# A change to a kernel

A Trainium2 kernel in Tile for eight cores. Each change is traced through the code before it is run; then its result is given, and at the end why.

## The inputs

From the reference program:

~~~python
kernel_name = 'mk_metaformer_d1_conv_nchw384_r2_16ce35'
~~~

The reference program's inputs, by name, type and shape, before any split over the cores:

~~~text
x: bfloat16 [16, 192, 32, 32]
L0_conv_temperature: bfloat16 [8, 1, 1]
L0_conv_qkv_w: bfloat16 [576, 192]
L0_conv_qkv_b: bfloat16 [576]
L0_conv_proj_w: bfloat16 [192, 192]
L0_conv_proj_b: bfloat16 [192]
L0_ffn_gate_w: bfloat16 [192, 4]
L0_ffn_gate_b: bfloat16 [4]
L0_ffn_w1: bfloat16 [4, 192, 768]
L0_ffn_b1: bfloat16 [4, 768]
L0_ffn_w2: bfloat16 [4, 768, 192]
L0_ffn_b2: bfloat16 [4, 192]
~~~

## The kernel

This version passes the check below. Parts that the changes do not touch are left out, as marked.

~~~python
import math
from concourse import bass, mybir
from concourse.masks import make_identity
BF = mybir.dt.bfloat16
F32 = mybir.dt.float32
I32 = mybir.dt.int32
ACT = mybir.ActivationFunctionType
OP = mybir.AluOpType
AX = mybir.AxisListType
ET = mybir.EngineType
def input_shard_spec():
    return {"x": (("core_a", "core_b", "hbm"), None, None, None)}
def kernel(tc, ins, outs):
    nc = tc.nc
    out = outs[0]
    x = ins["x"]
    p = "L0_conv_"
    f = "L0_ffn_"
    PE, DVE, SC, POOL, SP = nc.tensor, nc.vector, nc.scalar, nc.gpsimd, nc.sync
    with (
        tc.sbuf_pool(name="const", bufs=1) as cp,
        tc.sbuf_pool(name="work", bufs=2) as wk,
        tc.sbuf_pool(name="small", bufs=4) as sm,
        tc.sbuf_pool(name="probs", bufs=6) as pp,
        tc.psum_pool(name="ps_s", bufs=3) as ps_s,
        tc.psum_pool(name="ps_o", bufs=1) as ps_o,
        tc.psum_pool(name="ps_m", bufs=1) as ps_m,
        tc.manual_schedule(engines={ET.PE, ET.Activation, ET.DVE, ET.Pool}),
    ):
        SC.preload_act_table(ACT.Abs_reciprocal_sqrt)
        xs = [cp.tile([96, 2, 1024], BF, name=f"x{b}") for b in range(2)]
        xv = [x[b].rearrange("(t p) h w -> p t (h w)", p=96) for b in range(2)]
        wq = cp.tile([96, 6, 192], BF, name="wq")
# ... lines 34 to 38 left out
        braw = cp.tile([128, 2], BF, name="braw")
        DVE.memset(braw[:], 0.0)
        traw = cp.tile([128, 1], BF, name="traw")
# ... lines 42 to 48 left out
        temp1 = cp.tile([128, 8], BF, name="temp1")
# ... lines 50 to 53 left out
        qkvb = cp.tile([128, 384], BF, name="qkvb")
        SP.dma_start(out=qkvb[:], in_=ins[p + "qkv_b"][0:384].unsqueeze(0).broadcast_to([128, 384]))
        SP.dma_start(out=xs[1][:], in_=xv[1])
        wp = cp.tile([96, 2, 192], BF, name="wp")
        SP.dma_start(out=wp[:], in_=ins[p + "proj_w"].rearrange("(t p) c -> p t c", p=96))
        ident = cp.tile([128, 128], BF, name="ident")
        wTp = cp.tile([96, 2, 2, 4, 32], BF, name="wTp")
        blk = cp.tile([128, 128], BF, name="blk")
        ones = cp.tile([96, 96], BF, name="ones")
        eps6 = cp.tile([96, 1], F32, name="eps6")
        make_identity(nc, ident[:])
        DVE.memset(ones[:], 1.0)
        DVE.memset(eps6[:], 1e-6)
        DVE.memset(wTp[:], 0.0)
        POOL.memset(blk[:], 0.0)
        for h in range(4):
            POOL.memset(blk[32 * h : 32 * h + 24, 32 * h : 32 * h + 32], 1.0)
        id24 = ident[:].rearrange("p (h d) -> p h d", d=32)[:, :, 24:25]
        POOL.tensor_copy(blk[:].rearrange("p (h d) -> p h d", d=32)[:, :, 24:25], id24)
        state = {"due": 0, "set": [], "more": 0, "bank": "m", "open": False, "sent": -1}
        def mis(shape, dt, name):
            if state["bank"] == "s":
                return ps_s.tile(shape, dt, name=name, tag="s")
            return ps_m.tile(shape, dt, name=name, tag="m")
        def rsqrt(dst, src, shape, tag):
            y0 = sm.tile(shape, F32, name="y0", tag=tag + "y0", bufs=1)
            a = sm.tile(shape, F32, name="ra", tag=tag + "ra", bufs=1)
            y1 = sm.tile(shape, F32, name="y1", tag=tag + "y1", bufs=1)
            def guess():
                DVE.tensor_scalar(y0[:].bitcast(I32), src.bitcast(I32), -0.5, float(0x5F3759DF), OP.mult, OP.add)
            def it(cur, nxt):
                DVE.scalar_tensor_tensor(a[:], cur, -0.5, cur, OP.mult, OP.mult)
                DVE.tensor_tensor(a[:], a[:], src, OP.mult)
                DVE.scalar_tensor_tensor(nxt, a[:], 1.5, cur, OP.add, OP.mult)
            return [lambda: (guess(), it(y0[:], y1[:])), lambda: it(y1[:], dst)]
        warm = cp.tile([128, 512], BF, name="warm")
        DVE.memset(warm[:], 0.0)
        wps = ps_o.tile([128, 512], F32, name="wps", tag="o")
        for i in range(8):
            PE.matmul(wps[:], warm[:, 0:128], warm[:], start=i == 0, stop=i == 7)
        def busy(n):
            for _ in range(n):
                PE.matmul(wps[:], warm[:, 0:128], warm[:], start=True, stop=True)
        wsum = sm.tile([96, 6], F32, name="wsum", bufs=1)
        wmean = sm.tile([96, 6], F32, name="wmean", bufs=1)
        wc = cp.tile([96, 6, 192], BF, name="wc")
        wT = cp.tile([96, 2, 576], BF, name="wT")
        def centre(ts, t0, n):
            DVE.tensor_reduce(wsum[:, t0 : t0 + n], wq[:, t0 : t0 + n, :], AX.X, OP.add)
            DVE.tensor_scalar(wmean[:, t0 : t0 + n], wsum[:, t0 : t0 + n], 1.0 / 192, None, OP.mult)
            for t in ts:
                DVE.tensor_scalar(wc[:, t, :], wq[:, t, :], wmean[:, t : t + 1], None, OP.subtract)
        centre((0, 2), 0, 4)
        psA = ps_m.tile([96, 2, 2, 96], BF, name="psA", tag="m")
        for cc in range(2):
            for i, t in enumerate((0, 2)):
                PE.transpose(psA[:, cc, i, :], wc[:, t, cc * 96 : (cc + 1) * 96], ident[0:96, 0:96])
        xsq = cp.tile([96, 2, 1024], BF, name="xsq0", tag="hT1")
        xn = cp.tile([96, 2, 1024], BF, name="xn", tag="hT0")
# ... lines 113 to 115 left out
        for cc in range(2):
# ... lines 117 to 119 left out
        for hf in range(2):
            sl = slice(hf * 512, hf * 512 + 512)
            s = ps_s.tile([96, 2, 512], F32, name="lnps", tag="s")
            for i, src in enumerate((xs[0], xsq)):
                for cc in range(2):
                    PE.matmul(s[:, i, :], ones[:], src[:, cc, sl], start=cc == 0, stop=cc == 1)
            st0.append(s)
        busy(10)
        m2 = [wk.tile([96, 512], F32, name="m2", tag="uqb") for _ in range(2)]
        var = [wk.tile([96, 512], F32, name="var", tag="urn") for _ in range(2)]
        rstd0 = [wk.tile([96, 512], BF, name="rstd0", tag="osb") for _ in range(2)]
        m24 = cp.tile([128, 1], F32, name="m24")
        DVE.tensor_reduce(m24[:], id24, AX.XY, OP.add)
        tv = cp.tile([128, 1], F32, name="tv")
        DVE.tensor_copy(tv[:], traw[:])
        bv2 = cp.tile([128, 2], F32, name="bv2")
        DVE.tensor_copy(bv2[:], braw[:])
        na = cp.tile([128, 1], F32, name="na")
        DVE.scalar_tensor_tensor(na[:], tv[:], -1.0, tv[:], OP.mult, OP.min)
        tm = cp.tile([128, 1], F32, name="tm")
        DVE.tensor_scalar(tm[:], tv[:], -1.0, 1.0, OP.mult, OP.add)
        bqo = cp.tile([128, 1], F32, name="bqo")
        bsq = cp.tile([128, 2], F32, name="bsq")
        tq = cp.tile([128, 1], F32, name="tq")
# ... lines 144 to 146 left out
        tempf = cp.tile([128, 8], F32, name="tempf")
        DVE.tensor_copy(tempf[:], temp1[:])
        tabs = cp.tile([128, 8], F32, name="tabs")
        DVE.scalar_tensor_tensor(tabs[:], tempf[:], -1.0, tempf[:], OP.mult, OP.max)
        tneg = cp.tile([128, 8], F32, name="tneg")
        DVE.tensor_scalar(tneg[:], tabs[:], -1.0, None, OP.mult)
        tflag = cp.tile([1, 2], F32, name="tflag")
        DVE.tensor_reduce(tflag[:, 0:1], tabs[0:1, :], AX.X, OP.max)
        tflagi = cp.tile([1, 1], I32, name="tflagi")
# ... lines 156 to 163 left out
        m24n = cp.tile([128, 1], F32, name="m24n")
# ... lines 165 to 179 left out
        qkT = [cp.tile([128, 4, 1024], BF, name=f"qkT{b}") for b in range(2)]
        def unit_a(w, hf):
            sl = slice(hf * 512, hf * 512 + 512)
            s = ps_s.tile([128, 2, 512], F32, name="un", tag="s")
# ... lines 184 to 191 left out
            sq = wk.tile([128, 512], BF, name="usq", tag="usq")
            SC.activation(sq[:], s[:, 0, :], ACT.Square, bias=bsq[:, w : w + 1])
            qb = wk.tile([128, 512], F32, name="uqb", tag="uqb")
# ... lines 195 to 199 left out
        def unit_b(w, hf, u):
            s, sq, qb = u
            sl = slice(hf * 512, hf * 512 + 512)
            PE.matmul(s[:, 1, :], blk[:], sq[:], start=True, stop=True)
            rn = wk.tile([128, 512], F32, name="urn", tag="urn")
            SC.activation(rn[:], s[:, 1, :], ACT.Abs_reciprocal_sqrt)
            DVE.scalar_tensor_tensor(qkT[0][:, 2 * w, sl], rn[:], 1e12, qb[:], OP.min, OP.mult)
        def wt_prep(ts, dst):
            ps = ps_m.tile([96, 2, 2, 96], BF, name="wps", tag="m")
            for cc in range(2):
                for i, t in enumerate(ts):
                    PE.transpose(ps[:, cc, i, :], wc[:, t, cc * 96 : (cc + 1) * 96], ident[0:96, 0:96])
            for cc in range(2):
                DVE.tensor_copy(dst(cc), ps[:, cc, :, :])
# ... lines 214 to 229 left out
        va = [cp.tile([128, 8, 8, 32], BF, name=f"va{b}") for b in range(2)]
# ... lines 231 to 233 left out
        qkn = cp.tile([128, 8, 4, 4, 32], BF, name="qkn")
        POOL.memset(qkn[:, :, :, :, 24:32], 0.0)
        POOL.memset(qkn[:, :, 2:4, :, 24:25], 1.0)
        sel4 = cp.tile([128, 4], BF, name="sel4")
        POOL.tensor_copy(sel4[:].unsqueeze(2), id24)
        gwa = cp.tile([128, 4], BF, name="gwa")
        gwb = cp.tile([128, 4], BF, name="gwb")
        gwr = cp.tile([128, 4], BF, name="gwr")
# ... lines 242 to 245 left out
        w1x = cp.tile([128, 3, 4, 3, 128], BF, name="w1x")
        wrow = cp.tile([128, 4, 768], BF, name="wrow", tag="every0")
# ... lines 248 to 261 left out
        pb = cp.tile([128, 192], BF, name="pb")
        POOL.memset(pb[:], 0.0)
        SP.dma_start(out=pb[24:25, :], in_=ins[p + "proj_b"][:].unsqueeze(0))
        bv = cp.tile([128, 2, 128], BF, name="bv")
# ... lines 266 to 272 left out
        w2 = cp.tile([128, 4, 6, 192], BF, name="w2")
        for e in range(4):
            SP.dma_start(out=w2[:, e, :, :], in_=ins[f + "w2"][e].rearrange("(k p) c -> p k c", p=128))
        b2b = cp.tile([16, 4, 192], BF, name="b2b")
# ... lines 277 to 279 left out
        aT = [cp.tile([128, 2, 512], BF, name=f"aT{k}") for k in range(2)]
        yt = cp.tile([128, 4, 384], BF, name="yt")
        POOL.memset(yt[:, :, 319:320], 1.0)
        POOL.memset(yt[:, :, 383:384], 1.0)
        yT = [cp.tile([128, 3, 512], BF, name="yT0")]
        x1 = [cp.tile([128, 4, 192], F32, name=f"x1_{k}", tag=f"x1_{k % 3}") for k in range(4)]
        hT = {}
        gat = [cp.tile([128, 4, 4], F32, name=f"gat{k}") for k in range(4)]
        pw = cp.tile([128, 2, 192], BF, name="pw")
        gws = {}
        def prep_wt(ts, g):
            def go():
                for t in ts:
                    if t % 2:
                        DVE.tensor_scalar(wc[:, t, :], wq[:, t, :], wmean[:, t : t + 1], None, OP.subtract)
                ps = mis([96, 2, 2, 96], BF, "wps")
                for cc in range(2):
                    for i, t in enumerate(ts):
                        PE.transpose(ps[:, cc, i, :], wc[:, t, cc * 96 : (cc + 1) * 96], ident[0:96, 0:96])
                for cc in range(2):
                    dst = wT[:, cc, 0:384].rearrange("p (w g o) -> p w g o", w=2, g=2)[:, :, g, :]
                    DVE.tensor_copy(dst, ps[:, cc, :, :])
            return go
        def prep_offsets():
            for t in range(8):
                POOL.tensor_copy(qkn[:, t, 0:2, :, 24], tneg[:].rearrange("p (g h) -> p g h", g=2))
        def prep_proj():
            wpp = cp.tile([96, 2, 8, 32], BF, name="wpp")
# ... lines 308 to 318 left out
        def prep_bias():
            ps = mis([128, 192], F32, "wps")
            for g in range(2):
                PE.matmul(ps[:], bv[:, g, :], pw[:, g, :], start=g == 0, stop=g == 1)
            t = sm.tile([128, 192], F32, name="pbt", bufs=1)
            DVE.tensor_tensor(t[:], ps[:], pb[:], OP.add)
            DVE.tensor_tensor(pw[:, 0, :], pw[:, 0, :], t[:], OP.add)
        def prep_w1(e, u, i, eng):
            wr = wrow[:, e, :].rearrange("p (j u q) -> p u j q", u=2, q=128)
            sl = slice(64 * u, 64 * u + (63 if i == 2 else 64))
            eng.tensor_tensor(w1x[sl, i, e, :, :], w1x[sl, i, e, :, :], wr[sl, u, :, :], OP.subtract)
        def prep_gates():
            ga = sm.tile([128, 4], F32, name="ga", bufs=1)
            DVE.tensor_tensor(ga[:], gwa[:], gwr[:], OP.subtract)
            hi = cp.tile([128, 4], BF, name="gahi")
            DVE.tensor_copy(hi[:], ga[:])
            lo = cp.tile([128, 4], BF, name="galo")
            DVE.tensor_tensor(lo[:], ga[:], hi[:], OP.subtract)
            gb = sm.tile([64, 4], F32, name="gb", bufs=1)
            DVE.tensor_tensor(gb[:], gwb[0:64, :], gwr[0:64, :], OP.subtract)
            bb = cp.tile([128, 4], BF, name="gbb")
            DVE.memset(bb[:], 0.0)
            DVE.tensor_copy(bb[0:64, :], gb[:])
            gl = cp.tile([64, 4], BF, name="gblo")
# ... lines 343 to 345 left out
            zr = cp.tile([1, 4], BF, name="gbz")
# ... lines 347 to 349 left out
        class Qk:
            def __init__(self, b):
                self.b = b
                self.qk = cp.tile([128, 8, 4, 96], BF, name=f"qk{b}", tag="qk")
                self.n2 = cp.tile([128, 4, 8, 4], F32, name=f"n2{b}", tag="n2")
                self.rn = cp.tile([128, 4, 8, 4], F32, name=f"rn{b}", tag="rn")
                self.rstd = cp.tile([128, 8], F32, name=f"rstd{b}", tag="rstd")
                self.red = []
            def square(self):
                self.x2 = cp.tile([96, 2, 1024], BF, name=f"xsq{self.b}", tag="hT1")
                for h in range(2):
                    sl = slice(h * 512, (h + 1) * 512)
                    POOL.tensor_tensor(self.x2[:, :, sl], xs[1][:, :, sl], xs[1][:, :, sl], OP.mult)
            def stats(self):
                ps = mis([128, 8, 4], F32, "stps")
                for t in range(8):
                    sl = slice(t * 128, (t + 1) * 128)
                    for cc in range(2):
                        PE.matmul(ps[:, t, 0:2], xs[1][:, cc, sl], ones[:, 0:2], start=cc == 0, stop=cc == 1)
                    for cc in range(2):
                        PE.matmul(ps[:, t, 2:4], self.x2[:, cc, sl], ones[:, 0:2], start=cc == 0, stop=cc == 1)
                self.st = sm.tile([128, 8, 4], F32, name="stsb", bufs=1)
                DVE.tensor_copy(self.st[:], ps[:])
            def stats_items(self):
                v2 = sm.tile([128, 8], F32, name="v2")
                def go():
                    mu = sm.tile([128, 8], F32, name="mu")
                    DVE.tensor_scalar(mu[:], self.st[:, :, 0], 1.0 / 192, None, OP.mult)
                    mu2 = sm.tile([128, 8], F32, name="mu2")
                    DVE.tensor_tensor(mu2[:], mu[:], mu[:], OP.mult)
                    vr = sm.tile([128, 8], F32, name="vr")
                    DVE.scalar_tensor_tensor(vr[:], self.st[:, :, 2], 1.0 / 192, mu2[:], OP.mult, OP.subtract)
                    DVE.tensor_scalar(v2[:], vr[:], 0.0, 1e-6, OP.max, OP.add)
                return [go] + rsqrt(self.rstd[:], v2[:], [128, 8], "st")
            def part(self, ts, runs, gs):
                src = xn if self.b == 0 else xs[1]
                n, nt = len(range(4)[gs]), len(ts)
                ps = mis([128, nt, n, 96], F32, "qkps")
                for j, t in enumerate(ts):
                    sl = slice(t * 128, (t + 1) * 128)
                    i = 0
                    for g0, ng in runs:
                        for cc in range(2):
                            PE.matmul(
                                ps[:, j, i : i + ng, :],
                                src[:, cc, sl],
                                wT[:, cc, g0 * 96 : (g0 + ng) * 96],
                                start=cc == 0,
# ... lines 398 to 401 left out
                for j, t in enumerate(ts):
                    dst = self.qk[:, t, gs, :]
                    if self.b == 0:
                        DVE.tensor_tensor(dst, ps[:, j, :, :], bias, OP.add)
                    else:
                        DVE.scalar_tensor_tensor(
                            dst, ps[:, j, :, :], self.rstd[:, t : t + 1], bias, OP.mult, OP.add
                        )
                    sqt = wk.tile([128, n, 96], BF, name="sqt", tag="sqt", bufs=4)
                    DVE.tensor_tensor(sqt[:], dst, dst, OP.mult)
                    self.red.append((t, gs, sqt))
            def reduce(self, left=0):
                while len(self.red) > left:
                    t, gs, sqt = self.red.pop(0)
                    DVE.tensor_reduce(
                        self.n2[:, gs, t, :], sqt[:].rearrange("p g (h d) -> p g h d", d=24), AX.X, OP.add
                    )
            def norm_items(self, gs):
                n = len(range(4)[gs])
                nn = sm.tile([128, n, 8, 4], F32, name="nn", tag=f"nn{n}", bufs=1)
                rs = self.rs = sm.tile([128, n, 8, 4], F32, name="rs", tag=f"rs{n}", bufs=1)
                def floor():
                    self.reduce()
                    DVE.tensor_scalar(nn[:], self.n2[:, gs, :, :], 1e-24, None, OP.max)
                def fin():
                    for i, g in enumerate(range(4)[gs]):
                        if g < 2:
                            tb = tempf[:, 4 * g : 4 * g + 4].unsqueeze(1).broadcast_to([128, 8, 4])
                            DVE.tensor_tensor(rs[:, i, :, :], rs[:, i, :, :], tb, OP.mult)
                return [floor] + rsqrt(rs[:], nn[:], [128, n, 8, 4], f"nr{n}") + [fin]
            def scale(self, t, gs, eng):
                for i, g in enumerate(range(4)[gs]):
                    eng.tensor_tensor(
                        qkn[:, t, g, :, 0:24],
                        self.qk[:, t, g, :].rearrange("p (h d) -> p h d", d=24),
                        self.rs[:, i, t, :].unsqueeze(2).broadcast_to([128, 4, 24]),
                        OP.mult,
                    )
            def trans(self, j, gs):
                n = len(range(4)[gs])
                ps = mis([128, n, 512], BF, "tps")
                for i, g in enumerate(range(4)[gs]):
                    for t in range(4):
                        PE.transpose(
                            ps[:, i, t * 128 : (t + 1) * 128],
                            qkn[:, j * 4 + t, g, :, :].rearrange("p h d -> p (h d)"),
                            ident[:],
                        )
                DVE.tensor_copy(qkT[self.b][:, gs, j * 512 : (j + 1) * 512], ps[:])
# ... lines 451 to 465 left out
            def job(self, runs, gs, trs, per):
                n = len(range(4)[gs])
                its = []
                for t in range(0, 8, per):
                    def go(ts=tuple(range(t, t + per))):
                        self.part(ts, runs, gs)
                        self.reduce(2)
# ... lines 473 to 487 left out
        mx = cp.tile([128, 8, 8], F32, name="mx")
        mxb = cp.tile([128, 8, 8], BF, name="mxb")
        def fallback(b, gs, nts):
            with tc.If(flag != 0):
                for g in gs:
                    for hh in range(4):
                        h = 4 * g + hh
                        r = slice(32 * hh, 32 * hh + 24)
                        for nt in nts:
                            ps = ps_s.tile([128, 2, 512], F32, name="mps", tag="s")
# ... lines 498 to 507 left out
                for g in gs:
                    for nt in nts:
                        sl = slice(nt * 128, (nt + 1) * 128)
                        em = wk.tile([128, 4, 32], BF, name="emx", tag="usq")
                        DVE.memset(em[:], 0.0)
                        DVE.tensor_copy(em[:, :, 24], mxb[:, 4 * g : 4 * g + 4, nt])
                        ps = ps_s.tile([128, 128], F32, name="eps", tag="s")
# ... lines 515 to 519 left out
        qs = {key: [] for key in ("v0", "prep", "tr", "norm", "proj", "gate", "stat", "part", "v", "ffn2")}
        end = {key: 0.0 for key in qs}
        fs = {"T": 0.0, "D": 0.0, "cols": 0, "tol": 0.2}
        KEEP = (800, 800)
        def dve(us):
            us *= 1.0 if now_seq[0] < 4 else 0.8
            fs["D"] = max(fs["D"], fs["T"]) + us
            return fs["D"]
        def head(key):
            lst = qs[key]
            return lst[0] if lst and end[key] + lst[0][1] <= fs["T"] + fs["tol"] else None
        def run(key):
            c, gap, fn, us = qs[key].pop(0)
            if us:
                end[key] = dve(us)
            fn()
        def free_items(ahead=1.0):
            for key in qs:
                while head(key) and head(key)[0] == 0 and (fs["D"] - fs["T"] < ahead or head(key)[3] == 0):
                    run(key)
        def pick(keys=None):
            for key in keys or qs:
                it = head(key)
                if it and it[0]:
                    fs["cols"] += it[0]
                    run(key)
                    return True
            return False
        def slot(two=False, base=0.9, least=1.9, keys=None):
            fs["cols"] = 0
            if back:
                back.pop(0)()
            pick(keys)
            if two:
                state["bank"] = "s"
                pick()
                state["bank"] = "m"
            free_items(1.6 if now_seq[0] < 4 else 2.8)
            fs["T"] += max(least, base + fs["cols"] / 1700)
        def keep(dst):
            while fs["cols"] < KEEP[now_seq[0] < 4]:
                n = min(512, KEEP[now_seq[0] < 4] - fs["cols"])
                PE.matmul(dst[:, 0:n], warm[:, 0:128], warm[:, 0:n], start=True, stop=True, skip_group_check=True)
                fs["cols"] += n
        def burn(n):
            ps = ps_s.tile([128, 512], F32, name="dps", tag="s")
            for _ in range(n):
                PE.matmul(ps[:], warm[:, 0:128], warm[:], start=True, stop=True, skip_group_check=True)
        banks_all = ["m", "s", "s", "s"]
        def wide(n=1, keys=None):
            for _ in range(n):
                banks_all.append(banks_all.pop(0))
                state["bank"] = banks_all[-1]
                fs["cols"] = 0
                if now_seq[0] > 3:
                    fs["tol"] = 0.1
                    free_items(2.0)
                if not pick(keys):
                    fs["T"] += 0.3
                state["bank"] = "m"
                if now_seq[0] < 4:
                    free_items(2.0)
                else:
                    fs["tol"] = 0.9
                fs["T"] += fs["cols"] / 1700
        def left(keys):
            return [it for key in keys for it in qs[key] if it[0]]
        def finish(keys):
            while any(qs[key] for key in keys):
                wide(1, keys)
        def pv(st, mt, pts):
# ... lines 591 to 603 left out
            if mt + w == 8:
                osb = wk.tile([128, 512], BF, name="osb", tag="osb")
                DVE.tensor_copy(osb[:, 0:n], o[:, 0:n])
                done(osb)
        def flush(n=1):
            while pend and n:
                pv(*pend.pop(0))
                n -= 1
        def quad(b, blk, g, mt, st):
# ... lines 613 to 615 left out
            tiles = [ps_s.tile([128, 2, 512], F32, name="s", tag="s") for _ in range(2)]
            keep(tiles[0][:, 0, :])
            for u in range(4 // nt):
                for j in range(2):
                    for hp in (1, 0):
                        r = slice(32 * (2 * hp + j), 32 * (2 * hp + j) + 25)
                        PE.matmul(
                            tiles[hp][:, j, u * n : u * n + n],
                            qkT[b][r, 2 + g, (mt + u) * 128 : (mt + u + 1) * 128],
                            qkT[b][r, g, q0 : q0 + n],
                            start=True,
                            stop=True,
                            skip_group_check=True,
                        )
            pts = []
            for hp in range(2):
                pt = pp.tile([128, 2, 512], BF, name="pt", tag="pt")
                SC.activation(pt[:], tiles[hp][:], ACT.Exp)
                pts.append(pt)
            two = len(left(("norm", "proj", "gate", "ffn2"))) > 2 and now_seq[0] >= 4
            if state["due"]:
                two = len(left(state["set"])) + state["more"] > state["due"]
                state["due"] -= 1
            if len(pend) >= 2:
                flush()
            if mt == 0:
                st[3] = ps_o.tile([128, 512], F32, name="o", tag="o")
            pend.append((st, mt, pts))
            slot(two)
        def norm_items(blk, g, osb):
            s_, t0, nt = blk
            n, c0 = nt * 128, t0 * 128
            cell = {}
            def den():
                ps = mis([128, 4 * nt], F32, "dnps")
                for nt_ in range(nt):
                    PE.matmul(
                        ps[:, nt_ * 4 : nt_ * 4 + 4],
                        osb[:, nt_ * 128 : (nt_ + 1) * 128],
                        sel4[:],
                        start=True,
                        stop=True,
                    )
                r = sm.tile([128, 16], F32, name="rden")
                DVE.reciprocal(r[:, 0 : 4 * nt], ps[:])
                rb = cell["r"] = wk.tile([128, 16, 32], BF, name="rdenb", tag="rdenb")
                DVE.tensor_copy(
                    rb[:, 0 : 4 * nt, :], r[:, 0 : 4 * nt].unsqueeze(2).broadcast_to([128, 4 * nt, 32])
                )
            def mul():
                ps = mis([128, n], F32, "bcps")
                for t in range(nt):
                    PE.matmul(
                        ps[:, t * 128 : (t + 1) * 128],
                        cell["r"][:, t * 4 : t * 4 + 4, :].rearrange("p h d -> p (h d)"),
                        ident[:],
                        start=True,
                        stop=True,
                    )
                DVE.tensor_tensor(aT[s_ % 2][:, g, c0 : c0 + n], osb[:, 0:n], ps[:], OP.mult)
            return [(100, 0.1, den, 0.55), (128 * nt, 0.1, mul, 0.15 * nt)]
        def proj_items(blk):
            s_, t0, nt = blk
            b, nh = s_ // 2, s_ % 2
            id_ = f"{s_}{t0}"
            mv = cp.tile([128, nt, 2], F32, name=f"mv{id_}", tag=f"mv{nt}")
            rs = cp.tile([128, nt], F32, name=f"rsn{id_}", tag=f"rsn{nt}")
            a, y, xr = aT[s_ % 2], yt, x1[s_]
            def proj(t):
                ps = mis([128, 2, 192], F32, "pps")
                for j in range(2):
                    c0 = (t0 + t + j) * 128
                    sl = slice(c0, c0 + 128)
                    xl = slice(nh * 512 + c0, nh * 512 + c0 + 128)
                    for g in range(2):
                        PE.matmul(
                            ps[:, j, :], a[:, g, sl], pw[:, g, :], start=g == 0, stop=False, skip_group_check=True
                        )
                    for cc in range(2):
                        PE.matmul(
                            ps[:, j, cc * 96 : (cc + 1) * 96],
                            xs[b][:, cc, xl],
                            ident[0:96, 0:96],
                            start=False,
                            stop=cc == 1,
                            skip_group_check=True,
                        )
                DVE.tensor_copy(xr[:, t0 + t : t0 + t + 2, :], ps[:])
                for j in range(2):
                    st = sm.tile([128, 6], F32, name="st")
                    DVE.bn_stats(st[:], ps[:, j, :])
                    DVE.bn_aggr(mv[:, t + j, :], st[:])
            ve = sm.tile([128, nt], F32, name="ve", tag=f"ve{nt}")
            def var_eps():
                DVE.tensor_scalar(ve[:], mv[:, :, 1], 1e-5, None, OP.add)
            def norm(t):
                for c0, d0, n in ((0, 0, 128), (128, 256, 63)):
                    DVE.tensor_scalar(
                        y[:, t0 + t, d0 : d0 + n],
                        xr[:, t0 + t, c0 : c0 + n],
                        mv[:, t, 0:1],
                        rs[:, t : t + 1],
                        OP.subtract,
                        OP.mult,
                    )
            def dup(t):
                t2 = slice(t0 + t, t0 + t + 2)
                POOL.tensor_copy(y[:, t2, 128:192], y[:, t2, 64:128])
                POOL.tensor_copy(y[:, t2, 192:256], y[:, t2, 0:64])
                POOL.tensor_copy(y[:, t2, 320:383], y[:, t2, 256:319])
            def tr(c0, n):
                ps = mis([128, n, nt * 128], BF, "trps")
                for cc in range(n):
                    for t in range(nt):
                        PE.transpose(
                            ps[:, cc, t * 128 : (t + 1) * 128],
                            y[:, t0 + t, (c0 + cc) * 128 : (c0 + cc + 1) * 128],
                            ident[:],
                        )
                DVE.tensor_copy(yT[s_ % 2][:, c0 : c0 + n, t0 * 128 : (t0 + nt) * 128], ps[:])
# ... lines 736 to 747 left out
        def gate_items(blk):
# ... lines 749 to 752 left out
            def tmp(shape, name):
                return sm.tile(shape, F32, name=name, tag=f"{name}{nt}", bufs=2)
            def gates():
                ps = mis(b3, F32, "gps")
                for t in range(nt):
                    sl = slice((t0 + t) * 128, (t0 + t + 1) * 128)
                    PE.matmul(ps[:, t, :], yT[s_ % 2][:, 0, sl], gws["a"][:], start=True, stop=False)
                    PE.matmul(ps[:, t, :], yT[s_ % 2][:, 0, sl], gws["al"][:], start=False, stop=False)
                    PE.matmul(ps[:, t, :], yT[s_ % 2][:, 2, sl], gws["b"][:], start=False, stop=True)
                gs = cell["s"] = tmp(b3, "gs")
                DVE.tensor_copy(gs[:], ps[:])
            def g1():
                gs = cell["s"]
                m1 = tmp([128, nt], "m1")
                DVE.tensor_reduce(m1[:], gs[:], AX.X, OP.max)
                sc = cell["c"] = tmp(b3, "sc")
                DVE.tensor_tensor(sc[:], gs[:], m1[:].unsqueeze(2).broadcast_to(b3), OP.subtract)
            def tanh():
                th = cell["th"] = tmp(b3, "th")
                SC.activation(th[:], cell["c"][:], ACT.Tanh, scale=0.5)
            def ex():
                th = cell["th"]
                a = tmp(b3, "exa")
                DVE.tensor_scalar(a[:], th[:], -1.0, 1.0, OP.mult, OP.add)
                r = tmp(b3, "exr")
                DVE.reciprocal(r[:], a[:])
                e = cell["e"] = tmp(b3, "ex")
                DVE.scalar_tensor_tensor(e[:], th[:], 1.0, r[:], OP.add, OP.mult)
            def g1b():
                sc = cell["c"]
                s2 = tmp(b3, "s2")
                DVE.tensor_scalar(s2[:], sc[:], 0.0, -3.0e38, OP.is_ge, OP.mult)
                s3 = tmp(b3, "s3")
                DVE.tensor_tensor(s3[:], s2[:], sc[:], OP.add)
                m2_ = tmp([128, nt], "m2_")
                DVE.tensor_reduce(m2_[:], s3[:], AX.X, OP.max)
                mk = tmp(b3, "mk")
                DVE.tensor_tensor(mk[:], sc[:], m2_[:].unsqueeze(2).broadcast_to(b3), OP.is_ge)
                cell["k"] = mk
            def g2():
                ex, mk = cell["e"], cell["k"]
                em = tmp(b3, "em")
                DVE.tensor_tensor(em[:], mk[:], ex[:], OP.mult)
                se = tmp([128, nt], "se")
                DVE.tensor_reduce(se[:], ex[:], AX.X, OP.add)
                cell["m"], cell["d"] = em, se
            def g2b():
                em, se = cell["m"], cell["d"]
                sme = tmp([128, nt], "sme")
                DVE.tensor_reduce(sme[:], em[:], AX.X, OP.add)
                dn = tmp([128, nt], "dn")
                DVE.scalar_tensor_tensor(dn[:], se[:], 1e-9, sme[:], OP.mult, OP.add)
                rd = tmp([128, nt], "rd")
                DVE.reciprocal(rd[:], dn[:])
                DVE.tensor_tensor(
                    gk[:, t0 : t0 + nt, :], em[:], rd[:].unsqueeze(2).broadcast_to(b3), OP.mult
                )
            def g3():
                gb = sm.tile([128, 4 * nt], BF, name="gb", tag=f"gb{nt}", bufs=2)
                DVE.tensor_copy(gb[:], gk[:, t0 : t0 + nt, :].rearrange("p t e -> p (t e)"))
                ps = mis([4 * nt, 128], BF, "gtps")
                PE.transpose(ps[:], gb[:], ident[:])
                gT = cell["t"] = cp.tile([16, 128], BF, name=f"gT{s_}{t0}", tag="gT")
                DVE.tensor_copy(gT[0 : 4 * nt, :], ps[:])
            def g4(h):
                ps = mis([128, 2, 192], F32, "gbps")
                for j in range(2):
                    PE.matmul(
                        ps[:, j, :],
                        cell["t"][0 : 4 * nt, :],
                        b2b[0 : 4 * nt, 2 * h + j, :],
                        start=True,
                        stop=True,
                    )
                t2 = slice(t0 + 2 * h, t0 + 2 * h + 2)
                DVE.tensor_tensor(x1[s_][:, t2, :], x1[s_][:, t2, :], ps[:], OP.add)
            its = [(150, 0.1, gates, 0.2), (0, -2, g1, 0.4), (0, -2, g1b, 0.9), (0, -0.5, tanh, 0.01)]
            its += [(0, 1.0, ex, 0.6), (0, -2, g2, 0.3), (0, -2, g2b, 0.9), (100, 0.1, g3, 0.3)]
            its += [(400, 0.1 if h == 0 else -2, lambda h=h: g4(h), 0.5) for h in range(nt // 2)]
            return its + [(0, -9, lambda: half_done(blk), 0.0)]
        halves = {}
        def half_done(blk):
            halves[blk] = halves.get(blk, 0) + 1
            if halves[blk] == 2:
                qs["ffn2"].extend(ffn2_items(blk))
        def ffn1_chunk(blk, c):
            s_, t0, nt = blk
            n, c0 = nt * 128, t0 * 128
            if c == 0 and t0 == 0:
                while s_ > 1 and s_ - 2 not in sent_all:
                    wide()
                hT[s_] = cp.tile([128, 24, 512], BF, name=f"hT_{s_}", tag=f"hT{s_ % 2}")
            s = ps_s.tile([128, 2, 512], F32, name="s", tag="s")
            w = 4 // nt
            for u in range(w):
                e, jp = (c * w + u) // 3, (c * w + u) % 3
                for i in range(3):
                    for j, r in enumerate((slice(0, 64), slice(64, 128))):
                        PE.matmul(
                            s[:, j, u * n : u * n + n],
                            w1x[r, i, e, jp, :],
                            yT[s_ % 2][r, i, c0 : c0 + n],
                            start=i == 0,
                            stop=i == 2,
                        )
            dst = hT[s_][:, 2 * w * c : 2 * w * c + 2 * w, c0 : c0 + n]
            SC.activation(
                dst.rearrange("p (u j) q -> p j u q", j=2), s[:].rearrange("p j (u q) -> p j u q", u=w), ACT.Gelu
            )
        ots = {}
        sent_all = []
        def ffn2(blk, t, es):
            s_ = blk[0]
            if s_ not in ots:
                ots[s_] = cp.tile([128, 4, 192], BF, name=f"ot{s_}", tag="ot", bufs=2)
            ps = mis([128, len(es), 192], F32, "f2ps")
            sl = slice(t * 128, (t + 1) * 128)
            for i, e in enumerate(es):
                for q in range(6):
                    PE.matmul(ps[:, i, :], hT[s_][:, e * 6 + q, sl], w2[:, e, q, :], start=q == 0, stop=q == 5)
            for i, e in enumerate(es):
                dst = ots[s_][:, t, :] if e == 3 else x1[s_][:, t, :]
                DVE.scalar_tensor_tensor(
                    dst, ps[:, i, :], gat[s_][:, t, e : e + 1], x1[s_][:, t, :], OP.mult, OP.add
                )
        def fin(s_, t0, n):
            ps = mis([96, 2, n * 128], BF, "trps")
            for t in range(n):
                for cc in range(2):
                    PE.transpose(
                        ps[:, cc, t * 128 : (t + 1) * 128], ots[s_][:, t0 + t, cc * 96 : (cc + 1) * 96], ident[:]
                    )
            send(s_, ps, t0 * 128, n * 128)
        def ffn2_items(blk):
            s_, t0, nt = blk
            items = []
            for t in range(t0, t0 + nt):
                items += [(1150, -9, lambda t=t, e=e: ffn2(blk, t, (e, e + 1)), 0.8) for e in (0, 2)]
                if t % 2:
                    items.append((500, 0.1, lambda t=t: fin(s_, t - 1, 2), 0.4))
            items.append((0, -9, lambda: sent_all.append(s_), 0.0))
            return items
        ov = out.rearrange("(r b) (c p) h w -> b p r c (h w)", b=2, p=96)
        def send(k, ps, c0, n):
            b, nh = k // 2, k % 2
            i = state["sent"] = state["sent"] + 1
            mine = cp.tile([96, 2, n], BF, name=f"mine{i}", tag=f"mine{i % 2}")
            every = cp.tile([96, 8, 2, n], BF, name=f"every{i}", tag=f"every{i % 2}")
            DVE.tensor_copy(mine[:], ps[:])
            with tc.collective(replica_groups=[list(range(8))], shared_outs=[every[:]], sems=1) as cc:
                (recv,) = cc.sems
                cc.remote_dma_broadcast_einops(every[:], mine[:], remote_sem=recv, repeat="R p c f -> S p R c f")
                cc.wait_inc(recv, 16, acquire=[every[:]])
            for c in range(2):
                SP.dma_start(out=ov[b, :, :, c, nh * 512 + c0 : nh * 512 + c0 + n], in_=every[:, :, c, :])
        q0, q1 = Qk(0), Qk(1)
        yT.append(cp.tile([128, 3, 512], BF, name="yT1", tag="qk"))
        odd = slice(1, 4, 2)
        def spawn(key, lst):
            return (0, -9, lambda: qs[key].extend(lst), 0.0)
        def v_items(q):
            return [(450, -9, lambda t=t: q.v((t, t + 1)), 0.6) for t in range(0, 8, 2)]
        qs["v0"] += [(c, min(i, 1) * 0.5, fn, us) for i, (c, gap, fn, us) in enumerate(v_items(q0))]
        qs["part"] += [(300, -9, prep_wt((1, 3), 1), 0.8), (0, -9, prep_offsets, 0.0)]
        qs["part"] += q0.job([(1, 1), (3, 1)], odd, [odd], 2)
        q0.done = False
        parts1 = q1.job([(0, 4)], slice(0, 4), [slice(2, 4), slice(0, 2)], 1)
        def start_b1():
            end["stat"] = end["prep"] = fs["T"]
            qs["stat"] += [(0, -9, q1.square, 0.01), (300, -9, prep_wt((0, 2), 0), 0.5), (700, 4.5, q1.stats, 0.1)]
            qs["stat"] += [(0, -2, fn, us) for fn, us in zip(q1.stats_items(), (0.9, 0.9, 0.7))]
            qs["stat"] += [spawn("part", parts1), spawn("v", v_items(q1))]
            qs["prep"] += [(400, 11, prep_proj, 0.8), (400, 0.1, prep_bias, 0.5), (0, -9, prep_gates, 1.0)]
            for e in range(4):
                for u in range(2):
                    for i in range(3):
                        eng = POOL
                        back.append(lambda e=e, u=u, i=i, eng=eng: prep_w1(e, u, i, eng))
        ready = []
        def after(blk, g):
            def done(osb):
                end["norm"] = max(end["norm"], dve(0.6))
                qs["norm"].extend(norm_items(blk, g, osb))
                if g == 1:
                    qs["norm"].append((0, -9, lambda: start_proj(blk), 0.0))
            def start_proj(blk):
                end["proj"] = max(end["proj"], end["norm"])
                qs["proj"].extend(proj_items(blk))
                qs["proj"].append((0, 0.1, lambda: ready.append(blk), 0.0))
            return done
        light = [key for key in qs if key != "ffn2"]
        def ffn_block(blk):
            qs["gate"].extend(gate_items(blk))
            for c in range(12):
                ffn1_chunk(blk, c)
                if c:
                    flush()
                    slot(base=1.0, least=1.1, keys=light)
            half_done(blk)
        blocks = [(0, 0, 4), (1, 0, 4), (2, 0, 4), (3, 0, 2), (3, 2, 2)]
        seq = [(0, 0), (1, 0), (0, 1), (1, 1), (2, 0), (2, 1), (3, 0), (3, 1), (4, 0), (4, 1)]
        set0 = ("v0", "part", "tr")
        set1 = ("stat", "part", "tr", "v")
        for i, (k, g) in enumerate(seq):
            now_seq[0] = i
            blk = blocks[k]
            s_, t0, nt = blk
            b = s_ // 2
            if i == 0:
                fallback(0, (0,), range(8))
                state.update(due=16, set=set0, more=30)
            elif i == 2:
                while not q0.done:
                    wide(1, ("tr",))
                burn(2)
                fallback(0, (1,), range(8))
                state.update(due=16, set=set1 + ("prep", "norm", "proj"), more=30)
            elif i == 4:
                finish(set1)
                burn(2)
                fallback(1, (0, 1), range(8))
                fs["tol"] = 0.9
            st = [blk, b, g, None, after(blk, g)]
            for mt in range(0, 8, 4 // nt):
                quad(b, blk, g, mt, st)
                if (i, mt) == (0, 5):
                    start_b1()
                if ready and ready[0][0] < 3 and not back and i >= 4 and len(left(("gate", "ffn2"))) < 2:
                    ffn_block(ready.pop(0))
        flush(9)
        while ready[0][0] < 3:
            ffn_block(ready.pop(0))
        A, B = blocks[3:]
        qs["gate"].extend(gate_items(A))
        for c in range(6):
            ffn1_chunk(A, c)
            wide(2)
        half_done(A)
        while B not in ready:
            wide()
        qs["gate"].extend(gate_items(B))
        for c in range(6):
            ffn1_chunk(B, c)
            wide(2)
        half_done(B)
        finish(qs)
~~~

## The check

Each version is built for the chip and then run in the instruction-level simulator with its race detector on. The run must end, and the outputs must be finite and agree with the reference within bounds. A version can fail by a data race, a semaphore race, a deadlock, NaN or inf, wrong values, a read of memory that it has not written, or a refusal by the build. The simulator fills memory that was never written with NaN and refuses most reads of bytes that still belong to an earlier tile. Tile gives a tile its slot at its first write; tiles of one tag take their slots in the order in which the code first writes them, while other ready work may be reordered; a deadlock over slots is found when the kernel is built.

## Change 1, to the kernel above

~~~diff
--- before.py
+++ after.py
@@ -70,10 +70,11 @@
             POOL.memset(blk[32 * h : 32 * h + 24, 32 * h : 32 * h + 32], 1.0)
         id24 = ident[:].rearrange("p (h d) -> p h d", d=32)[:, :, 24:25]
         POOL.tensor_copy(blk[:].rearrange("p (h d) -> p h d", d=32)[:, :, 24:25], id24)
-        state = {"due": 0, "set": [], "more": 0, "bank": "m", "open": False, "sent": -1}
+        state = {"due": 0, "set": [], "more": 0, "bank": "m", "sent": -1, "f2": None}
         def mis(shape, dt, name):
             if state["bank"] == "s":
                 return ps_s.tile(shape, dt, name=name, tag="s")
+            state["f2"] = None
             return ps_m.tile(shape, dt, name=name, tag="m")
         def rsqrt(dst, src, shape, tag):
             y0 = sm.tile(shape, F32, name="y0", tag=tag + "y0", bufs=1)
@@ -373,11 +374,11 @@
             def stats_items(self):
                 v2 = sm.tile([128, 8], F32, name="v2")
                 def go():
-                    mu = sm.tile([128, 8], F32, name="mu")
+                    mu = sm.tile([128, 8], F32, name="mu", bufs=1)
                     DVE.tensor_scalar(mu[:], self.st[:, :, 0], 1.0 / 192, None, OP.mult)
-                    mu2 = sm.tile([128, 8], F32, name="mu2")
+                    mu2 = sm.tile([128, 8], F32, name="mu2", bufs=1)
                     DVE.tensor_tensor(mu2[:], mu[:], mu[:], OP.mult)
-                    vr = sm.tile([128, 8], F32, name="vr")
+                    vr = sm.tile([128, 8], F32, name="vr", bufs=1)
                     DVE.scalar_tensor_tensor(vr[:], self.st[:, :, 2], 1.0 / 192, mu2[:], OP.mult, OP.subtract)
                     DVE.tensor_scalar(v2[:], vr[:], 0.0, 1e-6, OP.max, OP.add)
                 return [go] + rsqrt(self.rstd[:], v2[:], [128, 8], "st")
@@ -656,7 +657,7 @@
                         start=True,
                         stop=True,
                     )
-                r = sm.tile([128, 16], F32, name="rden")
+                r = sm.tile([128, 16], F32, name="rden", bufs=2)
                 DVE.reciprocal(r[:, 0 : 4 * nt], ps[:])
                 rb = cell["r"] = wk.tile([128, 16, 32], BF, name="rdenb", tag="rdenb")
                 DVE.tensor_copy(
@@ -812,23 +813,10 @@
                 DVE.tensor_copy(gb[:], gk[:, t0 : t0 + nt, :].rearrange("p t e -> p (t e)"))
                 ps = mis([4 * nt, 128], BF, "gtps")
                 PE.transpose(ps[:], gb[:], ident[:])
-                gT = cell["t"] = cp.tile([16, 128], BF, name=f"gT{s_}{t0}", tag="gT")
+                gT = gTs[blk] = cp.tile([16, 128], BF, name=f"gT{s_}{t0}", tag=f"gT{len(gTs) % 2}")
                 DVE.tensor_copy(gT[0 : 4 * nt, :], ps[:])
-            def g4(h):
-                ps = mis([128, 2, 192], F32, "gbps")
-                for j in range(2):
-                    PE.matmul(
-                        ps[:, j, :],
-                        cell["t"][0 : 4 * nt, :],
-                        b2b[0 : 4 * nt, 2 * h + j, :],
-                        start=True,
-                        stop=True,
-                    )
-                t2 = slice(t0 + 2 * h, t0 + 2 * h + 2)
-                DVE.tensor_tensor(x1[s_][:, t2, :], x1[s_][:, t2, :], ps[:], OP.add)
             its = [(150, 0.1, gates, 0.2), (0, -2, g1, 0.4), (0, -2, g1b, 0.9), (0, -0.5, tanh, 0.01)]
             its += [(0, 1.0, ex, 0.6), (0, -2, g2, 0.3), (0, -2, g2b, 0.9), (100, 0.1, g3, 0.3)]
-            its += [(400, 0.1 if h == 0 else -2, lambda h=h: g4(h), 0.5) for h in range(nt // 2)]
             return its + [(0, -9, lambda: half_done(blk), 0.0)]
         halves = {}
         def half_done(blk):
@@ -861,26 +849,52 @@
             )
         ots = {}
         sent_all = []
-        def ffn2(blk, t, es):
+        gTs = {}
+        def ffn2(blk, t, es, defer=False):
             s_ = blk[0]
             if s_ not in ots:
                 ots[s_] = cp.tile([128, 4, 192], BF, name=f"ot{s_}", tag="ot", bufs=2)
-            ps = mis([128, len(es), 192], F32, "f2ps")
+            if state["bank"] == "m" and state["f2"] is not None:
+                ps = state["f2"]
+            else:
+                ps = mis([128, len(es), 192], F32, "f2ps")
+                if state["bank"] == "m":
+                    state["f2"] = ps
             sl = slice(t * 128, (t + 1) * 128)
             for i, e in enumerate(es):
                 for q in range(6):
-                    PE.matmul(ps[:, i, :], hT[s_][:, e * 6 + q, sl], w2[:, e, q, :], start=q == 0, stop=q == 5)
-            for i, e in enumerate(es):
-                dst = ots[s_][:, t, :] if e == 3 else x1[s_][:, t, :]
-                DVE.scalar_tensor_tensor(
-                    dst, ps[:, i, :], gat[s_][:, t, e : e + 1], x1[s_][:, t, :], OP.mult, OP.add
-                )
-        def fin(s_, t0, n):
-            ps = mis([96, 2, n * 128], BF, "trps")
+                    PE.matmul(
+                        ps[:, i, :],
+                        hT[s_][:, e * 6 + q, sl],
+                        w2[:, e, q, :],
+                        start=q == 0,
+                        stop=q == 5,
+                        skip_group_check=True,
+                    )
+            def evac():
+                for i, e in enumerate(es):
+                    dst = ots[s_][:, t, :] if e == 3 else x1[s_][:, t, :]
+                    DVE.scalar_tensor_tensor(
+                        dst, ps[:, i, :], gat[s_][:, t, e : e + 1], x1[s_][:, t, :], OP.mult, OP.add
+                    )
+            if defer:
+                return evac
+            evac()
+        def fin(blk, t0, n):
+            s_, b0, nt = blk
+            ps = mis([96, 2, n * 128], F32, "trps")
             for t in range(n):
                 for cc in range(2):
-                    PE.transpose(
-                        ps[:, cc, t * 128 : (t + 1) * 128], ots[s_][:, t0 + t, cc * 96 : (cc + 1) * 96], ident[:]
+                    c = slice(cc * 96, (cc + 1) * 96)
+                    dst = ps[:, cc, t * 128 : (t + 1) * 128]
+                    PE.matmul(dst, ots[s_][:, t0 + t, c], ident[:], start=True, stop=False, skip_group_check=True)
+                    PE.matmul(
+                        dst,
+                        b2b[0 : 4 * nt, t0 + t - b0, c],
+                        gTs[blk][0 : 4 * nt, :],
+                        start=False,
+                        stop=True,
+                        skip_group_check=True,
                     )
             send(s_, ps, t0 * 128, n * 128)
         def ffn2_items(blk):
@@ -889,7 +903,7 @@
             for t in range(t0, t0 + nt):
                 items += [(1150, -9, lambda t=t, e=e: ffn2(blk, t, (e, e + 1)), 0.8) for e in (0, 2)]
                 if t % 2:
-                    items.append((500, 0.1, lambda t=t: fin(s_, t - 1, 2), 0.4))
+                    items.append((600, 0.1, lambda t=t: fin(blk, t - 1, 2), 0.4))
             items.append((0, -9, lambda: sent_all.append(s_), 0.0))
             return items
         ov = out.rearrange("(r b) (c p) h w -> b p r c (h w)", b=2, p=96)
@@ -928,7 +942,11 @@
                     for i in range(3):
                         eng = POOL
                         back.append(lambda e=e, u=u, i=i, eng=eng: prep_w1(e, u, i, eng))
-        ready = []
+        ready, ready_ = [], []
+        def admit():
+            if ready and ready[0] == (3, 0, 2):
+                ready_.append(ready.pop(0))
+                qs["gate"].extend(gate_items((3, 0, 2)))
         def after(blk, g):
             def done(osb):
                 end["norm"] = max(end["norm"], dve(0.6))
@@ -979,20 +997,54 @@
                     start_b1()
                 if ready and ready[0][0] < 3 and not back and i >= 4 and len(left(("gate", "ffn2"))) < 2:
                     ffn_block(ready.pop(0))
+                admit()
+        def go(key, bank="m"):
+            while qs[key] and not qs[key][0][0]:
+                run(key)
+            state["bank"] = bank
+            run(key)
+            state["bank"] = "m"
+            while qs[key] and not qs[key][0][0]:
+                run(key)
+        def f2(blk, t, es, bank):
+            state["bank"] = bank
+            r = ffn2(blk, t, es, True)
+            state["bank"] = "m"
+            return r
+        A, B = blocks[3:]
+        while A not in ready_:
+            if ready and ready[0][0] < 3:
+                ffn_block(ready.pop(0))
+            admit()
+            wide()
+        finish(("norm", "proj", "gate", "ffn2"))
         flush(9)
-        while ready[0][0] < 3:
-            ffn_block(ready.pop(0))
-        A, B = blocks[3:]
-        qs["gate"].extend(gate_items(A))
-        for c in range(6):
+        ffn1_chunk(A, 0)
+        go("norm")
+        ffn1_chunk(A, 1)
+        go("norm")
+        ffn1_chunk(A, 2)
+        go("proj")
+        for c in range(3, 6):
             ffn1_chunk(A, c)
-            wide(2)
-        half_done(A)
-        while B not in ready:
-            wide()
+        ev = [f2(A, 0, (0, 1), "m"), f2(A, 0, (2, 3), "s")]
+        go("proj", "s")
+        for e in ev:
+            e()
+        f2(A, 1, (0, 1), "s")()
         qs["gate"].extend(gate_items(B))
-        for c in range(6):
-            ffn1_chunk(B, c)
-            wide(2)
-        half_done(B)
-        finish(qs)
+        go("gate")
+        ffn1_chunk(B, 0)
+        ffn1_chunk(B, 1)
+        f2(A, 1, (2, 3), "m")()
+        ffn1_chunk(B, 2)
+        fin(A, 0, 2)
+        ffn1_chunk(B, 3)
+        f2(B, 2, (0, 1), "m")()
+        ffn1_chunk(B, 4)
+        f2(B, 3, (0, 1), "m")()
+        ffn1_chunk(B, 5)
+        f2(B, 2, (2, 3), "m")()
+        go("gate", "s")
+        f2(B, 3, (2, 3), "m")()
+        fin(B, 2, 2)
~~~

### Trace

1. Hunks in order.
- `state` drops "open" and gains "f2"; `mis` clears "f2" whenever it hands out a `ps_m` tile (tag m).
- `mu`, `mu2`, `vr` go from 4 slots to 1; `rden` from 4 to 2.
- `g3` stores its tile in `gTs[blk]` under tags gT0/gT1; `g4` and its items go.
- `ffn2` may reuse the last m-bank tile and may return its evacuation; `fin` becomes fp32 identity matmuls plus a bias matmul.
- `ffn2_items` passes `blk` to `fin`.
- `ready_` and `admit` queue block A's gates early.
- The tail is rewritten as a hand-ordered list with `go` and `f2`.

2. Space. `gT` is 128 bf16 = 256 B, and a second tag adds 256 B. Savings: three [128, 8] fp32 tiles lose 3 slots each, 3·3·32 = 288 B; `rden` loses 2·64 = 128 B. The net is −160 B. PSUM slots: `ps_s` 3 × 4096 B, `ps_o` and `ps_m` one bank each, 8 banks. The new `fin` tile [96, 2, 256] fp32 is 2048 B, exactly one bank. It fits.

3. One slot for `mu`, `mu2`, `vr`: `go` in `stats_items` writes and reads each once, for q1 only among the printed lines. `rden` is written by `DVE.reciprocal` and read by the next `DVE.tensor_copy`; two slots cannot stall on themselves.

4. Does `fin` compute the same values? The first matmul has lhsT `ots[..., c]` [128, 96] and rhs `ident` [128, 128], giving the transpose [96, 128] in fp32. The second has lhsT `b2b[0:4*nt, t0+t-b0, c]` and rhs `gTs[blk][0:4*nt, :]`, giving [96, 128]. That is the transpose of the removed `cell["t"].T @ b2b[:, 2h+j]`, with the same block-relative index. For B, t0 = 2, b0 = 2, so indices are 0 and 1. The bias formerly entered `x1` before the `ots` rounding; adding it after is a rounding difference only. Operands are bf16 at partition 0.

5. Accumulation bits in `fin`. Each 128-column group is start, then accumulate, consecutively on PE. The next group's start clears the bank's bits but, as the Trainium skill's PSUM page states, not data, and the earlier group needs no more adding. `mine` is then copied from fp32 to bf16 by DVE. Correct.

6. Can the reused `ffn2` tile be stale? `state["f2"]` is set only after `mis` with bank m, and any later m-bank `mis` clears it. The direct `ps_m.tile` calls printed are all early. Bank "s" calls leave the m tile owned. So at reuse the slot still belongs to `ps`. Shape is always 2 × 192, since `es` has two entries everywhere.

7. Reuse race: PE writes `ps[:, 0, :]` again while DVE may still read `ps[:, 1, :]` of the previous use. Same bank, two engines, which would be a collision. Tile serializes same-bank pairs of different engines within a tensor, and the evacuations precede the new matmuls in code order. It closes there.

8. Deferred evacuation. `ev` holds an m tile (A, 0, experts 0,1) and an s tile (experts 2,3). If an m-bank tile were first written before `e()`, the single `ps_m` slot would wait for a later read. Between them runs `go("proj", "s")`: one column item in bank s, with any zero-column items before and after it. Printed zero-width work such as `var_eps`, `norm` and `dup` takes no PSUM. The exact item list of `proj_items` is left out; no printed line places an m allocation there. `ps_s` has 3 slots, two held. The evacuations then run in order: e0, e1, e2 into `x1`, e3 into `ots`.

9. gT slots. `len(gTs)` is evaluated before insertion: blocks 0, 1, 2, A, B take tags 0, 1, 0, 1, 0. Block 2's `g3` must follow block 0's `fin`. In the quad loop `ffn_block` starts only with fewer than 2 column entries left in gate and ffn2; the ffn2 list is FIFO, so when block 2 starts likely at most block 1's last `fin` remains. A's `g3` needs block 1's fins: all but possibly the last are likely done when block 2 starts, and the last likely runs before A's `g3`. B's `g3` runs after `finish((..., "ffn2"))`, which drains block 2, so gT0 is free.

10. Tail queue counts. `go` pops without testing emptiness, so an empty list would raise. After `flush(9)`, B's g = 1 `done` queues den, mul and `start_proj`. First `go("norm")` runs den; the second runs mul and then `start_proj`, filling "proj". `go("proj")` runs the one pair projection (nt = 2) and the zero-width items up to the next.

11. Could B's norm items be consumed earlier? Only if an `ffn_block` in the loop `while A not in ready_` called `flush` on the last pending entries; then `finish` would drain "norm" and `go("norm")` would fail. From i = 4 there are 16 quads for i = 4, 5 and 4 for each of i = 6..9, 32 in all. Block 0's ffn2 and gate work is about 12 column items, often two per slot, so blocks 0 and 1 fit by about i = 5 or 6. Block 2's attention ends at i = 5. It should be consumed around i = 6 or 7, and A, ending at i = 7, admitted in i = 8 or 9. That estimate depends on the timing model and is not exact.

12. Gates and experts for B. `go("gate")` runs gates and then g1 through g2b, stopping at g3 (width 100), so `gat[3]` is written before `f2(B, 2, (0, 1), "m")`. That call needs hT rows 0..11; chunk c writes rows 4c..4c+3, so chunks 0..2 suffice and chunk 3 precedes it. Experts 2,3 come after chunk 5. `go("gate", "s")` writes `gTs[B]` before `fin(B, 2, 2)`.

13. A's outputs: token tiles 0 and 1 each receive (0,1) then (2,3) before `fin(A, 0, 2)`, and `gTs[A]` was written by the end of `finish`. `half_done` reaches only 1 for A and for B, so no duplicate ffn2 items appear. Sends stay at 3·2 + 1 + 1 = 8, alternating tags as before.

14. Weighing. No fault is certain. The riskiest new access is the reuse of the `ps_m` tile in `ffn2`, closed by `state["f2"] = None` in `mis` and the same-bank ordering of Tile. The remaining doubt is the queue contents at `go("norm")` and `go("proj", "s")`, which rests on timing and left-out lines. The forecast is a pass.

Verdict before the run: it passes the check (chance of passing: 76 in 100).

### Result

The version passed the check.

## Why change 1 passed

A near version deadlocked:

~~~text
concourse.bass_interp.DeadlockException: Deadlock detected!
Tile trps_4342 (needed by I-4343, InstMatmult from kernel.py::731) is waiting for a slot of tag 'm' of pool 'ps_m' (bufs=1); all of that tag's slots are held by f2ps_4316.
If the tiles on a line above must be live at the same time, raise bufs= for their tag or give some of them another tag.
Core 0, ins I-4344, InstMatmult from kernel.py::731 deadlocked waiting for instruction I-4343, InstMatmult from kernel.py::731 to start in instruction I-4344
Core 0, ins I-4345, InstMatmult from kernel.py::731 deadlocked waiting for instruction I-4344, InstMatmult from kernel.py::731 to start in instruction I-4345
[cut]
~~~

From that version to this one:

~~~diff
--- before.py
+++ after.py
@@ -1029,5 +1029,5 @@
             ffn1_chunk(A, c)
         ev = [f2(A, 0, (0, 1), "m"), f2(A, 0, (2, 3), "s")]
-        go("proj")
+        go("proj", "s")
         for e in ev:
             e()
~~~

The tail holds an `ffn2` result unevacuated across a projection step. `f2(A, 0, (0, 1), "m")` writes its `f2ps` tile into `ps_m`, whose tag m has one slot, and returns `evac` without running it; `ev` runs only after the next `go`. Any `mis` call in bank "m" between those lines needs that slot, while the tile's only readers come later in the code.

`go("proj", "s")` closes this: it sets `state["bank"]` to "s" around the one item that has columns, so `mis` returns a `ps_s` tile. Of that pool's three slots, the second deferred `ffn2` tile and this item use two; the tile of the last `ffn1_chunk` is read by its own Gelu.

The near version ran `go("proj")`, default bank "m". Its message names tile `trps` waiting for tag 'm' of `ps_m` (bufs=1), held by `f2ps`: by its line, 731, it is the `PE.transpose` of `tr` asking for the slot of the first deferred tile. The matmul that needs it comes before the evacuations that would free the slot. The rule, one slot and a holder whose readers stand, in the order that `manual_schedule` fixes, behind work that needs the waiter, comes from the code and the message.

On a chip. No chip run of this version is shown, and a pass in the simulator leaves that open.

The trace in hindsight. The forecast was right. Step 8 decided it: it found the held m tile and the "s" bank that avoids it.

Step 8 also says "two held" of `ps_s`; only one deferred tile, (2, 3), is there, since (0, 1) is in `ps_m`; the `tr` item then makes two.

Step 10 is right on the first call, `go("proj")`, which runs the pair projection before any tile is deferred; the second call, `go("proj", "s")`, runs the transpose that the message names.

Step 11's "Only if" is too narrow: an `ffn_block` started in the quad loop after the last quad would also flush the last pending entries.

Step 2 is right on `gT`: 256 B added, 416 B saved, net −160 B. Step 9's tags 0, 1, 0, 1, 0 recount correctly.

Steps 8, 10 and 12 rested on left-out parts of `proj_items` and `gate_items`, step 11 on an estimate of the timing model. The pass settles that the queues were filled as needed in the build.

To carry over. When a change defers the read of a tile in a one-slot PSUM tag, check the bank of every allocation issued before that read, including those inside queued items that a helper pops.
